# A change to a kernel

A Trainium2 kernel in Tile. Each change is traced through the code before it is run; then its result is given, and at the end why.

## The reference

~~~python
import numpy as np
import jax
import jax.numpy as jnp
def _softmax(x, axis=-1):
    return jax.nn.softmax(x, axis=axis)
def _gelu(x):
    return jax.nn.gelu(x, approximate=True)
def _silu(x):
    return jax.nn.silu(x)
def _sigmoid(x):
    return jax.nn.sigmoid(x)
def _layernorm(x, axis=-1, eps=1e-05):
    m = jnp.mean(x, axis=axis, keepdims=True)
    v = jnp.var(x, axis=axis, keepdims=True)
    return (x - m) / jnp.sqrt(v + eps)
def _scatter_add(tgt, idx, src, axis=0):
    return tgt.at[idx].add(src)
def _segment_sum(src, seg, n):
    return jax.ops.segment_sum(src, seg, n)
kernel_name = 'mk_prb_d1_jaxref_r4_2cd30c'
def setup_inputs(seed: int=0):
    np.random.seed(seed)
    _w = jnp.asarray
    def _L0_attn_setup():
        import jax, jax.numpy as jnp
        import numpy as np
        NUM_HEADS = 16
        HIDDEN = 256
        HEAD_DIM = HIDDEN // NUM_HEADS
        B, L = (1, 512)
        key = jax.random.key(seed)
        ks = jax.random.split(key, 5)
        scale = 1.0 / np.sqrt(HIDDEN)
        x = jax.random.normal(ks[0], (B, L, HIDDEN), dtype=jnp.float32)
        Wq = jax.random.normal(ks[1], (HIDDEN, HIDDEN), dtype=jnp.float32) * scale
        Wk = jax.random.normal(ks[2], (HIDDEN, HIDDEN), dtype=jnp.float32) * scale
        Wv = jax.random.normal(ks[3], (HIDDEN, HIDDEN), dtype=jnp.float32) * scale
        Wo = jax.random.normal(ks[4], (HIDDEN, HIDDEN), dtype=jnp.float32) * scale
        return {'x': x, 'Wq': Wq, 'Wk': Wk, 'Wv': Wv, 'Wo': Wo}
    _L0_attn_in = _L0_attn_setup()
    def _L0_ffn_setup():
        import jax, jax.numpy as jnp
        import numpy as np
        B, S, H, I, E, TOP_K = (1, 512, 256, 512, 8, 2)
        key = jax.random.key(seed)
        ks = jax.random.split(key, 6)
        x = jax.random.normal(ks[0], (B, S, H), dtype=jnp.float32)
        Wr = jax.random.normal(ks[1], (H, E), dtype=jnp.float32) * (1.0 / np.sqrt(H))
        br = jnp.zeros((E,), dtype=jnp.float32)
        W1 = jax.random.normal(ks[2], (E, H, I), dtype=jnp.float32) * (1.0 / np.sqrt(H))
        W3 = jax.random.normal(ks[3], (E, H, I), dtype=jnp.float32) * (1.0 / np.sqrt(H))
        W2 = jax.random.normal(ks[4], (E, I, H), dtype=jnp.float32) * (1.0 / np.sqrt(I))
        return {'x': x, 'Wr': Wr, 'br': br, 'W1': W1, 'W3': W3, 'W2': W2}
    _L0_ffn_in = _L0_ffn_setup()
    _d = {'L0_attn_x': _L0_attn_in['x'], 'L0_attn_Wq': _L0_attn_in['Wq'], 'L0_attn_Wk': _L0_attn_in['Wk'], 'L0_attn_Wv': _L0_attn_in['Wv'], 'L0_attn_Wo': _L0_attn_in['Wo'], 'L0_ffn_Wr': _L0_ffn_in['Wr'], 'L0_ffn_br': _L0_ffn_in['br'], 'L0_ffn_W1': _L0_ffn_in['W1'], 'L0_ffn_W3': _L0_ffn_in['W3'], 'L0_ffn_W2': _L0_ffn_in['W2']}
    _x0 = _d['L0_attn_x']
    _d['L0_attn_x'] = jax.random.normal(jax.random.fold_in(jax.random.key(seed), 1), (8, 1024, 256), dtype=_x0.dtype)
    del _x0
    return _d
def reference(L0_attn_x, L0_attn_Wq, L0_attn_Wk, L0_attn_Wv, L0_attn_Wo, L0_ffn_Wr, L0_ffn_br, L0_ffn_W1, L0_ffn_W3, L0_ffn_W2):
    def _L0_attn_ref(x, Wq, Wk, Wv, Wo):
        import jax, jax.numpy as jnp
        import numpy as np
        NUM_HEADS = 16
        HIDDEN = 256
        HEAD_DIM = HIDDEN // NUM_HEADS
        B, L = (1, 512)
        Bx, Lx, _ = x.shape
        q = (x @ Wq.T).reshape(Bx, Lx, NUM_HEADS, HEAD_DIM)
        k = (x @ Wk.T).reshape(Bx, Lx, NUM_HEADS, HEAD_DIM)
        v = (x @ Wv.T).reshape(Bx, Lx, NUM_HEADS, HEAD_DIM)
        q = jax.nn.elu(q) + 1.0
        k = jax.nn.elu(k) + 1.0
        kv = jnp.einsum('blhd,blhe->blhde', k, v)
        kv_cumsum = jnp.cumsum(kv, axis=1)
        k_cumsum = jnp.cumsum(k, axis=1)
        out = jnp.einsum('blhd,blhde->blhe', q, kv_cumsum)
        denom = jnp.clip(jnp.einsum('blhd,blhd->blh', q, k_cumsum), 1e-06, None)
        out = out / denom[..., None]
        return out.reshape(Bx, Lx, HIDDEN) @ Wo.T
    def _L0_ffn_ref(x, Wr, br, W1, W3, W2):
        import jax, jax.numpy as jnp
        import numpy as np
        B, S, H, I, E, TOP_K = (1, 512, 256, 512, 8, 2)
        logits = jnp.einsum('bsh,he->bse', x, Wr) + br
        routing_weights, expert_indices = jax.lax.top_k(logits, TOP_K)
        routing_weights = jax.nn.softmax(routing_weights, axis=-1)
        c = jnp.sum(jax.nn.one_hot(expert_indices, E, dtype=x.dtype) * routing_weights[..., None], axis=-2)
        gate = jnp.einsum('bsh,ehi->besi', x, W1)
        up = jnp.einsum('bsh,ehi->besi', x, W3)
        h = jax.nn.silu(gate) * up
        y = jnp.einsum('besi,eih->besh', h, W2)
        out = jnp.einsum('bse,besh->bsh', c, y)
        return out
    x = L0_attn_x
    xn = _layernorm(x, axis=-1)
    x = x + _L0_attn_ref(xn, L0_attn_Wq, L0_attn_Wk, L0_attn_Wv, L0_attn_Wo) + _L0_ffn_ref(xn, L0_ffn_Wr, L0_ffn_br, L0_ffn_W1, L0_ffn_W3, L0_ffn_W2)
    return x
~~~

## The kernel

This version passes the check below.

~~~python
from contextlib import ExitStack
import concourse.bass as bass
import concourse.tile as tile
from concourse import mybir
from concourse._compat import with_exitstack
from concourse.masks import make_identity
F32 = mybir.dt.float32
I32 = mybir.dt.int32
AF = mybir.ActivationFunctionType
ALU = mybir.AluOpType
AX = mybir.AxisListType
P = 128
HEADS = 16
HD = 16
HALF = P // HD
PAIR = 2 * HD
EPS_NORM = 1e-5
EPS_DEN = 1e-6
@with_exitstack
def tile_attention_moe(
    ctx: ExitStack,
    tc: tile.TileContext,
    x: bass.AP,
    wqT: bass.AP,
    wkT: bass.AP,
    wvT: bass.AP,
    woT: bass.AP,
    wr: bass.AP,
    br: bass.AP,
    w1: bass.AP,
    w3: bass.AP,
    w2: bass.AP,
    out: bass.AP,
):
    nc = tc.nc
    B, L, H = x.shape
    E, _, I = w1.shape
    KC = H // P
    IC = I // P
    TB = 512
    NCH = TB // P
    N = B * L
    NBLK = N // TB
    BLK_PER_SEQ = L // TB
    NT = N // P
    NS = 2 * NT
    assert NS == P
    NF = NS + E - 1
    NFP = NF + 1
    xf = x.flatten_outer_dims().rearrange("(t c p) h -> t p c h", p=P, c=NCH)
    of = out.flatten_outer_dims().rearrange("(t c p) h -> t p c h", p=P, c=NCH)
    const = ctx.enter_context(tc.tile_pool(name="const", bufs=1))
    dram = ctx.enter_context(tc.tile_pool(name="dram", bufs=1, space=bass.MemoryType.DRAM))
    xpool = ctx.enter_context(tc.tile_pool(name="xpool", bufs=3))
    one = ctx.enter_context(tc.tile_pool(name="one", bufs=1))
    two = ctx.enter_context(tc.tile_pool(name="two", bufs=2))
    three = ctx.enter_context(tc.tile_pool(name="three", bufs=3))
    four = ctx.enter_context(tc.tile_pool(name="four", bufs=4))
    ps_mm = ctx.enter_context(tc.tile_pool(name="ps_mm", bufs=4, space=bass.MemoryType.PSUM))
    ps_y = ctx.enter_context(tc.tile_pool(name="ps_y", bufs=2, space=bass.MemoryType.PSUM))
    ps_t = ctx.enter_context(tc.tile_pool(name="ps_t", bufs=2, space=bass.MemoryType.PSUM))
    xn_d = dram.tile([N, H], F32, name="xn_d")
    xnT_d = dram.tile([NBLK, P, KC * TB], F32, name="xnT_d")
    base_d = dram.tile([NBLK, P, NCH * H], F32, name="base_d")
    y_d = dram.tile([2 * N + P, H], F32, name="y_d")
    xn_f = xn_d.rearrange("(t c p) h -> t p c h", p=P, c=NCH)
    y_f = y_d[0 : 2 * N, :].rearrange("(j t c p) h -> j t p c h", p=P, c=NCH, j=2)
    def load_x(t, name="xb"):
        xb = xpool.tile([P, NCH, H], F32, tag="xb", name=f"{name}{t}")
        nc.sync.dma_start(out=xb, in_=xf[t])
        return xb
    xbs = {t: load_x(t) for t in range(2)}
    wq_sb = const.tile([P, KC, H], F32, name="wq_sb")
    wkv_sb = const.tile([P, KC, 2, H], F32, name="wkv_sb")
    wo_sb = const.tile([P, KC, H], F32, name="wo_sb")
    wr_sb = const.tile([P, KC, E], F32, name="wr_sb")
    br_sb = const.tile([P, E], F32, name="br_sb")
    nc.scalar.dma_start(out=wr_sb, in_=wr.rearrange("(k p) e -> p k e", p=P))
    nc.scalar.dma_start(out=br_sb, in_=br.partition_broadcast(P))
    nc.scalar.dma_start(out=wq_sb, in_=wqT.rearrange("(k p) o -> p k o", p=P))
    nc.scalar.dma_start(out=wkv_sb[:, :, 0, :], in_=wkT.rearrange("(k p) o -> p k o", p=P))
    nc.scalar.dma_start(out=wkv_sb[:, :, 1, :], in_=wvT.rearrange("(k p) o -> p k o", p=P))
    nc.scalar.dma_start(out=wo_sb, in_=woT.rearrange("(k p) o -> p k o", p=P))
    w13_sb = const.tile([P, E * 2 * KC * I], F32, name="w13_sb")
    w2_sb = const.tile([P, E * IC * H], F32, name="w2_sb")
    w13_v = w13_sb.rearrange("p (e s k i) -> p e s k i", e=E, s=2, k=KC)
    w2_v = w2_sb.rearrange("p (e c h) -> p e c h", e=E, c=IC)
    def load_expert(e):
        nc.scalar.dma_start(out=w13_v[:, e, 0], in_=w1[e].rearrange("(k p) i -> p k i", p=P))
        nc.scalar.dma_start(out=w13_v[:, e, 1], in_=w3[e].rearrange("(k p) i -> p k i", p=P))
        nc.scalar.dma_start(out=w2_v[:, e], in_=w2[e].rearrange("(c p) h -> p c h", p=P))
    ident = const.tile([P, P], F32, name="ident")
    make_identity(nc, ident)
    causal = const.tile([P, P], F32, name="causal")
    nc.gpsimd.memset(causal, 1.0)
    nc.gpsimd.affine_select(
        out=causal, in_=causal, pattern=[[1, P]], compare_op=ALU.is_ge,
        fill=0.0, base=0, channel_multiplier=-1,
    )
    before = const.tile([P, P], F32, name="before")
    nc.gpsimd.memset(before, 1.0)
    nc.gpsimd.affine_select(
        out=before, in_=before, pattern=[[1, P]], compare_op=ALU.is_ge,
        fill=0.0, base=-1, channel_multiplier=-1,
    )
    ones = const.tile([P, P], F32, name="ones")
    nc.gpsimd.memset(ones, 1.0)
    own = const.tile([P, HALF], F32, name="own")
    nc.gpsimd.memset(own, 1.0)
    nc.gpsimd.affine_select(
        out=own, in_=own, pattern=[[-HD, HALF]], compare_op=ALU.is_ge,
        fill=0.0, base=0, channel_multiplier=1,
    )
    nc.gpsimd.affine_select(
        out=own, in_=own, pattern=[[HD, HALF]], compare_op=ALU.is_ge,
        fill=0.0, base=HD - 1, channel_multiplier=-1,
    )
    def iota(name, n, step, base, mult):
        it = const.tile([P, n], F32, name=name)
        nc.gpsimd.iota(
            it, pattern=[[step, n]], base=base, channel_multiplier=mult,
            allow_small_or_imprecise_dtypes=True,
        )
        return it
    cols = iota("cols", NFP, 1, 0, 0)
    desc = iota("desc", E, -1, E, 0)
    spare = iota("spare", 1, 0, 2 * N + 1, 1)
    ids = iota("ids", NS, P, 1, 1)
    neg_half = const.tile([P, NCH], F32, name="neg_half")
    nc.gpsimd.memset(neg_half, -0.5)
    own4 = const.tile([P, 4], F32, name="own4")
    nc.vector.tensor_tensor(own4, own[:, 0:4], own[:, 4:8], ALU.add)
    heads = const.tile([P, P], F32, name="heads")
    nc.vector.tensor_copy(
        heads.rearrange("p (h d) -> p h d", d=HD), own.unsqueeze(2).to_broadcast([P, HALF, HD])
    )
    va = const.tile([P, NCH, HALF, 2, PAIR], F32, name="va")
    nc.gpsimd.memset(va, 0.0)
    causal_b = causal.unsqueeze(1).to_broadcast([P, 4, P])
    own_q = own4.unsqueeze(2).to_broadcast([P, 4, P])
    heads_b = heads.unsqueeze(1).to_broadcast([P, KC, P])
    lg_all = const.tile([P, NT, E], F32, name="lg_all")
    def norm_route(t, xb):
        st = two.tile([P, NCH, 6], F32, tag="st", name="st")
        mv = two.tile([P, NCH, 2], F32, tag="mv", name="mv")
        for c in range(NCH):
            nc.vector.bn_stats(st[:, c, :], xb[:, c, :])
            nc.vector.bn_aggr(mv[:, c, :], st[:, c, :])
        ve = two.tile([P, NCH], F32, tag="ve", name="ve")
        nc.vector.tensor_scalar(ve, mv[:, :, 1], EPS_NORM, None, ALU.add)
        rstd = two.tile([P, NCH], F32, tag="rstd", name="rstd")
        nc.gpsimd.tensor_tensor(rstd, ve, neg_half, ALU.pow)
        xn = two.tile([P, NCH, H], F32, tag="big", name="xn")
        for c in range(NCH):
            nc.vector.tensor_scalar(
                xn[:, c, :], xb[:, c, :], mv[:, c, 0:1], rstd[:, c : c + 1],
                ALU.subtract, ALU.mult,
            )
        nc.sync.dma_start(out=xn_f[t], in_=xn)
        xnT = two.tile([P, KC, TB], F32, tag="xnT", name="xnT")
        for k in range(KC):
            tp = ps_t.tile([P, TB], F32, tag="t", name="tp")
            for c in range(NCH):
                nc.tensor.transpose(
                    tp[:, bass.ts(c, P)], xn[:, c, bass.ts(k, P)], ident
                )
            nc.scalar.copy(xnT[:, k, :], tp)
        nc.sync.dma_start(out=xnT_d[t], in_=xnT.rearrange("p k l -> p (k l)"))
        lg_ps = ps_y.tile([P, NCH, E], F32, tag="y", name="lg_ps")
        for c in range(NCH):
            for k in range(KC):
                nc.tensor.matmul(
                    lg_ps[:, c, :], lhsT=xnT[:, k, bass.ts(c, P)], rhs=wr_sb[:, k, :],
                    start=(k == 0), stop=(k == KC - 1),
                )
        nc.vector.tensor_tensor(
            lg_all[:, bass.ts(t, NCH), :], lg_ps,
            br_sb.unsqueeze(1).to_broadcast([P, NCH, E]), ALU.add,
        )
    for t in range(NBLK):
        norm_route(t, xbs.pop(t))
        if t + 2 < NBLK:
            xbs[t + 2] = load_x(t + 2)
        if t % 2:
            load_expert(t // 2)
    def big(name):
        return two.tile([P, NS, E], F32, tag="big", name=name)
    hit = big("hit")
    desc_b = desc.unsqueeze(1).to_broadcast([P, NT, E])
    best = const.tile([P, 2, NT], F32, name="best")
    cand = big("cand")
    lg = lg_all
    for j in range(2):
        nc.vector.tensor_reduce(best[:, j], lg, op=ALU.max, axis=AX.X)
        same = cand[:, bass.ts(j, NT), :]
        nc.vector.tensor_tensor(
            same, lg, best[:, j].unsqueeze(2).to_broadcast([P, NT, E]), ALU.is_equal
        )
        nc.vector.tensor_tensor(same, same, desc_b, ALU.mult)
        first = two.tile([P, NT], F32, tag="first", name="first")
        nc.vector.tensor_reduce(first, same, op=ALU.max, axis=AX.X)
        nc.vector.tensor_tensor(
            hit[:, bass.ts(j, NT), :], desc_b, first.unsqueeze(2).to_broadcast([P, NT, E]),
            ALU.is_equal,
        )
        if j == 0:
            rest = two.tile([P, NT, E], F32, tag="act", name="rest")
            nc.vector.scalar_tensor_tensor(
                rest.rearrange("p t e -> p (t e)"),
                hit[:, 0:NT, :].rearrange("p t e -> p (t e)"), -3.0e38,
                lg.rearrange("p t e -> p (t e)"), ALU.mult, ALU.add,
            )
            lg = rest
    wt = const.tile([P, 2, NT], F32, name="wt")
    diff = two.tile([P, NT], F32, tag="first", name="diff")
    nc.vector.tensor_tensor(diff, best[:, 1], best[:, 0], ALU.subtract)
    ed = two.tile([P, NT], F32, tag="first", name="ed")
    nc.scalar.activation(ed, diff, AF.Exp)
    den2 = two.tile([P, NT], F32, tag="den2", name="den2")
    nc.vector.tensor_scalar(den2, ed, 1.0, None, ALU.add)
    nc.vector.reciprocal(wt[:, 0], den2)
    nc.vector.tensor_tensor(wt[:, 1], ed, wt[:, 0], ALU.mult)
    tot_ps = ps_y.tile([P, E], F32, tag="y", name="tot_ps")
    for e in range(E):
        nc.tensor.matmul(
            tot_ps[:, e : e + 1], lhsT=hit[:, :, e], rhs=ones[:, 0:1], start=True, stop=True
        )
    tot = one.tile([P, E], F32, tag="tot", name="tot")
    nc.vector.tensor_copy(tot, tot_ps)
    size_ps = ps_y.tile([P, E], F32, tag="y", name="size_ps")
    nc.tensor.matmul(size_ps, lhsT=ones, rhs=tot, start=True, stop=True)
    tiles_i = one.tile([P, E], I32, tag="tiles_i", name="tiles_i")
    nc.vector.tensor_scalar(tiles_i, size_ps, float(P - 1), None, ALU.add)
    nc.vector.tensor_scalar(tiles_i, tiles_i, 7, None, ALU.arith_shift_right)
    upto = const.tile([P, E], F32, name="upto")
    nc.vector.tensor_copy(upto, tiles_i)
    size_t = one.tile([P, E], F32, tag="size_t", name="size_t")
    nc.vector.tensor_copy(size_t, tiles_i)
    for e in range(1, E):
        nc.vector.tensor_tensor(
            upto[:, e : e + 1], upto[:, e - 1 : e], size_t[:, e : e + 1], ALU.add
        )
    start_at = one.tile([P, E], F32, tag="start_at", name="start_at")
    nc.vector.tensor_tensor(start_at, upto, size_t, ALU.subtract)
    nc.vector.tensor_scalar(start_at, start_at, float(P), None, ALU.mult)
    past = big("past")
    te = one.tile([P, NS + E], F32, tag="te", name="te")
    for a, b in ((0, NS), (NS, NFP)):
        n = b - a
        nc.vector.tensor_tensor(
            past[0:1, 0:n, :], cols[0:1, a:b].unsqueeze(2).to_broadcast([1, n, E]),
            upto[0:1, :].unsqueeze(1).to_broadcast([1, n, E]), ALU.is_ge,
        )
        nc.vector.tensor_reduce(te[0:1, a:b], past[0:1, 0:n, :], op=ALU.add, axis=AX.X)
    te_i = const.tile([P, NS + E], I32, name="te_i")
    nc.vector.tensor_scalar(te_i[0:1, 0:NFP], te[0:1, 0:NFP], float(E - 1), None, ALU.min)
    earlier = big("earlier")
    nc.vector.tensor_tensor(
        earlier, before.unsqueeze(2).to_broadcast([P, NS, E]),
        tot.unsqueeze(1).to_broadcast([P, NS, E]), ALU.mult,
    )
    place = one.tile([P, NS], F32, tag="s0", name="place")
    for s in range(2):
        part = bass.ts(s, NT)
        pos_ps = ps_mm.tile([P, NT, E], F32, tag="mm", name="pos_ps")
        flat = pos_ps.rearrange("p t e -> p (t e)")
        nc.tensor.matmul(
            flat, lhsT=before, rhs=hit[:, part, :].rearrange("p t e -> p (t e)"),
            start=True, stop=False,
        )
        nc.tensor.matmul(
            flat, lhsT=ones, rhs=earlier[:, part, :].rearrange("p t e -> p (t e)"),
            start=False, stop=True,
        )
        pos = two.tile([P, NT, E], F32, tag="act", name="pos")
        nc.vector.tensor_tensor(
            pos, pos_ps, start_at.unsqueeze(1).to_broadcast([P, NT, E]), ALU.add
        )
        nc.vector.tensor_tensor(pos, pos, hit[:, part, :], ALU.mult)
        nc.vector.tensor_reduce(place[:, part], pos, op=ALU.add, axis=AX.X)
    place_i = one.tile([P, NS], I32, tag="s1", name="place_i")
    nc.vector.tensor_copy(place_i, place)
    lo_i = one.tile([P, NS], I32, tag="s0", name="lo_i")
    nc.vector.tensor_scalar(lo_i, place_i, P - 1, None, ALU.bitwise_and)
    hi_i = one.tile([P, NS], I32, tag="s2", name="hi_i")
    nc.vector.tensor_scalar(hi_i, place_i, 7, None, ALU.arith_shift_right)
    lo = const.tile([P, NS], F32, name="lo")
    nc.vector.tensor_copy(lo, lo_i)
    hi = const.tile([P, NS], F32, name="hi")
    nc.vector.tensor_copy(hi, hi_i)
    def elu1(dst, z, n):
        neg = two.tile([P, TB], F32, tag="neg", name="neg")
        nc.scalar.activation(neg[:, :n], z, AF.Relu, scale=-1.0)
        nc.scalar.activation(neg[:, :n], neg[:, :n], AF.Exp, scale=-1.0)
        nc.vector.scalar_tensor_tensor(dst, z, 0.0, neg[:, :n], ALU.max, ALU.add)
    def own_v(c, a, b):
        pairs = va[:, c, a:b].rearrange("p g s d -> p g (s d)")
        return pairs.rearrange("p g (q d) -> p g q d", d=HD)[:, :, 0:4:3, :]
    sums = [None]
    def project(t, xnT):
        qT = one.tile([P, KC, TB], F32, tag="qT", name="qT")
        for o in range(KC):
            z = ps_mm.tile([P, TB], F32, tag="mm", name="zq")
            for k in range(KC):
                nc.tensor.matmul(
                    z, lhsT=wq_sb[:, k, bass.ts(o, P)], rhs=xnT[:, k, :],
                    start=(k == 0), stop=(k == KC - 1),
                )
            elu1(qT[:, o, :], z, TB)
        kn = one.tile([P, NCH, H], F32, tag="kn", name="kn")
        for c in range(NCH):
            z = ps_mm.tile([P, 2, H], F32, tag="mm", name="zkv")
            for k in range(KC):
                nc.tensor.matmul(
                    z.rearrange("p a h -> p (a h)"),
                    lhsT=xnT[:, k, bass.ts(c, P)],
                    rhs=wkv_sb[:, k].rearrange("p a h -> p (a h)"),
                    start=(k == 0), stop=(k == KC - 1),
                )
            elu1(kn[:, c, :], z[:, 0, :], H)
            nc.scalar.copy(
                own_v(c, 0, HALF), z[:, 1, :].rearrange("p (g s d) -> p g s d", d=HD, s=2)
            )
        kT = one.tile([P, KC, TB], F32, tag="kT", name="kT")
        upto_t = two.tile([P, KC], F32, tag="upto_t", name="upto_t")
        rden = one.tile([P, KC, TB], F32, tag="rden", name="rden")
        fresh = t % BLK_PER_SEQ == 0
        for o in range(KC):
            tp = ps_t.tile([P, TB], F32, tag="t", name="tp")
            for c in range(NCH):
                nc.tensor.transpose(
                    tp[:, bass.ts(c, P)], kn[:, c, bass.ts(o, P)], ident
                )
            nc.scalar.copy(kT[:, o, :], tp)
            ksum = two.tile([P, TB], F32, tag="neg", name="ksum")
            nc.vector.tensor_tensor_scan(
                ksum, ones[:, 0:1].to_broadcast([P, TB]), kT[:, o, :],
                0.0 if fresh else sums[0][:, o : o + 1], ALU.mult, ALU.add,
            )
            nc.vector.tensor_copy(upto_t[:, o : o + 1], ksum[:, TB - 1 : TB])
            nc.vector.tensor_tensor(ksum, qT[:, o, :], ksum, ALU.mult)
            den = ps_mm.tile([P, TB], F32, tag="mm", name="den")
            nc.tensor.matmul(den, lhsT=heads, rhs=ksum, start=True, stop=True)
            nc.vector.tensor_scalar(rden[:, o, :], den, EPS_DEN, None, ALU.max)
            nc.vector.reciprocal(rden[:, o, :], rden[:, o, :])
        sums[0] = upto_t
        return qT, kT, kn, rden
    state = [None]
    def scores(c, qT, kT, kn, first, last):
        span = bass.ts(c, P)
        s_sb = []
        for hh in range(KC):
            qm = two.tile([P, 4, P], F32, tag="qm", name="qm")
            nc.gpsimd.tensor_tensor(
                qm, qT[:, hh, span].unsqueeze(1).to_broadcast([P, 4, P]), own_q, ALU.mult
            )
            for g in range(2):
                rows = slice(64 * g, 64 * g + 64)
                s_ps = ps_mm.tile([P, 4, P], F32, tag="mm", name="s_ps")
                nc.tensor.matmul(
                    s_ps.rearrange("p h l -> p (h l)"), lhsT=kT[rows, hh, span],
                    rhs=qm[rows].rearrange("p h l -> p (h l)"), start=True, stop=True,
                )
                sm = four.tile([P, 4, P], F32, tag="s_sb", name="s_sb")
                nc.vector.tensor_tensor(sm, s_ps, causal_b, ALU.mult)
                s_sb.append(sm)
        before_c = state[0]
        if not last:
            kv_ps = ps_t.tile([P, KC, P], F32, tag="t", name="kv_ps")
            for hh in range(KC):
                nc.tensor.matmul(
                    kv_ps[:, hh, :], lhsT=kn[:, c, bass.ts(hh, P)],
                    rhs=own_v(c, 4 * hh, 4 * hh + 4), start=True, stop=True,
                )
            new = three.tile([P, KC, P], F32, tag="kv", name="kv")
            nc.vector.tensor_tensor(new, kv_ps, heads_b, ALU.mult)
            if not first:
                nc.vector.tensor_tensor(new, new, before_c, ALU.add)
            state[0] = new
        return s_sb, before_c
    def attend(c, xb, s_sb, before_c, qT, rden, first):
        span = bass.ts(c, P)
        o_ps = ps_t.tile([P, KC, P], F32, tag="t", name="o_ps")
        if not first:
            for hh in range(KC):
                nc.tensor.matmul(
                    o_ps[:, hh, :], lhsT=before_c[:, hh, :], rhs=qT[:, hh, span],
                    start=(hh == 0), stop=False, skip_group_check=True,
                )
        for hh in range(KC):
            for par in range(2):
                for r in range(4):
                    h = 2 * r + par
                    nc.tensor.matmul(
                        o_ps[32 * r : 32 * r + 32, hh, :],
                        lhsT=va[:, c, 4 * hh + r, par, :],
                        rhs=s_sb[2 * hh + h // 4][:, h % 4, :],
                        start=(first and par == 0), stop=(par == 1), skip_group_check=True,
                    )
        oT = two.tile([P, KC, P], F32, tag="oT", name="oT")
        nc.vector.tensor_tensor(oT, o_ps, rden[:, :, span], ALU.mult)
        a_ps = ps_y.tile([P, H], F32, tag="y", name="a_ps")
        for hh in range(2):
            nc.tensor.matmul(
                a_ps, lhsT=oT[:, hh, :], rhs=wo_sb[:, hh, :],
                start=(hh == 0), stop=(hh == 1),
            )
        nc.vector.tensor_tensor(xb[:, c, :], a_ps, xb[:, c, :], ALU.add)
    def attention_steps(t, done):
        xb = load_x(t, "xa")
        xnT = two.tile([P, KC, TB], F32, tag="xnT", name="xnT")
        nc.sync.dma_start(out=xnT.rearrange("p k l -> p (k l)"), in_=xnT_d[t])
        qT, kT, kn, rden = project(t, xnT)
        yield
        for c in range(NCH):
            first = t % BLK_PER_SEQ == 0 and c == 0
            last = t % BLK_PER_SEQ == BLK_PER_SEQ - 1 and c == NCH - 1
            parts = scores(c, qT, kT, kn, first, last)
            yield
            attend(c, xb, *parts, qT, rden, first)
            if c == NCH - 1:
                done(t, xb)
            yield
    def keep(t, xb):
        nc.sync.dma_start(out=base_d[t], in_=xb.rearrange("p c h -> p (c h)"))
    def ffn_front(j):
        xg = three.tile([P, H], F32, tag="xg", name="xg")
        nc.gpsimd.indirect_dma_start(
            out=xg, out_offset=None, in_=xn_d[:, :],
            in_offset=bass.IndirectOffsetOnAxis(ap=src_i[:, j : j + 1], axis=0),
        )
        e = nc.values_load(
            te_i[0:1, j : j + 1], engines=[mybir.EngineType.PE], min_val=0, max_val=E - 1,
            skip_runtime_bounds_check_because="a minimum with E - 1 of a count",
        )
        tp = ps_t.tile([P, KC, P], F32, tag="t", name="xg_t")
        for k in range(KC):
            nc.tensor.transpose(tp[:, k, :], xg[:, bass.ts(k, P)], ident)
        xgT = two.tile([P, KC, P], F32, tag="xgT", name="xgT")
        nc.scalar.copy(xgT, tp)
        gu = []
        for s in range(2):
            ps = ps_mm.tile([P, I], F32, tag="mm", name="gu_ps")
            for k in range(KC):
                nc.tensor.matmul(
                    ps, lhsT=xgT[:, k, :],
                    rhs=w13_sb[:, bass.ds(e * (2 * KC * I) + (s * KC + k) * I, I)],
                    start=(k == 0), stop=(k == KC - 1),
                )
            gu.append(ps)
        act = two.tile([P, I], F32, tag="act", name="act")
        nc.scalar.activation(act, gu[0], AF.Silu)
        nc.vector.tensor_tensor(act, gu[1], act, ALU.mult)
        return j, e, act
    def ffn_back(j, e, h):
        tp = ps_t.tile([P, IC, P], F32, tag="t", name="h_t")
        for i in range(IC):
            nc.tensor.transpose(tp[:, i, :], h[:, bass.ts(i, P)], ident)
        hT = two.tile([P, IC, P], F32, tag="hT", name="hT")
        nc.scalar.copy(hT, tp)
        y_ps = ps_y.tile([P, H], F32, tag="y", name="y_ps")
        for i in range(IC):
            nc.tensor.matmul(
                y_ps, lhsT=hT[:, i, :], rhs=w2_sb[:, bass.ds(e * (IC * H) + i * H, H)],
                start=(i == 0), stop=(i == IC - 1),
            )
        y = three.tile([P, H], F32, tag="y", name="y")
        nc.vector.tensor_copy(y, y_ps)
        nc.gpsimd.indirect_dma_start(
            out=y_d[:, :],
            out_offset=bass.IndirectOffsetOnAxis(ap=dst_i[:, j : j + 1], axis=0),
            in_=y, in_offset=None,
        )
    def combine(t, xb):
        for j in range(2):
            y = two.tile([P, NCH, H], F32, tag="big", name="yc")
            nc.sync.dma_start(out=y, in_=y_f[j, t])
            for c in range(NCH):
                T = t * NCH + c
                nc.vector.scalar_tensor_tensor(
                    xb[:, c, :], y[:, c, :], wt[:, j, T : T + 1], xb[:, c, :],
                    ALU.mult, ALU.add,
                )
        nc.sync.dma_start(out=of[t], in_=xb)
    def fetch_combine(t):
        xb = xpool.tile([P, NCH, H], F32, tag="xb", name="xc")
        nc.sync.dma_start(out=xb.rearrange("p c h -> p (c h)"), in_=base_d[t])
        combine(t, xb)
    steps = attention_steps(0, keep)
    sm_ps = ps_y.tile([P, NFP], F32, tag="y", name="sm_ps")
    for T in range(NS):
        if T % 15 == 0:
            next(steps)
        row = three.tile([P, P], F32, tag="xg", name="row")
        nc.gpsimd.tensor_scalar(row, cols[:, 0:P], lo[:, T : T + 1], None, ALU.is_equal)
        col = three.tile([P, NFP], F32, tag="y", name="col")
        nc.vector.tensor_scalar(
            col, cols, hi[:, T : T + 1], ids[:, T : T + 1], ALU.is_equal, ALU.mult
        )
        nc.tensor.matmul(sm_ps, lhsT=row, rhs=col, start=(T == 0), stop=(T == NS - 1))
    for _ in steps:
        pass
    slot = one.tile([P, NFP], F32, tag="s0", name="slot")
    nc.vector.tensor_scalar(slot, sm_ps, -1.0, None, ALU.add)
    dst_f = one.tile([P, NFP], F32, tag="s1", name="dst_f")
    nc.vector.tensor_scalar(dst_f, slot, 0.0, spare[:, 0:1], ALU.is_lt, ALU.mult)
    dst_i = const.tile([P, NFP], I32, name="dst_i")
    nc.vector.tensor_tensor(dst_i, dst_f, slot, ALU.add)
    src_f = one.tile([P, NFP], F32, tag="s2", name="src_f")
    nc.vector.tensor_scalar(src_f, slot, float(N), -float(N), ALU.is_ge, ALU.mult)
    nc.vector.tensor_tensor(src_f, src_f, slot, ALU.add)
    src_i = const.tile([P, NFP], I32, name="src_i")
    nc.vector.tensor_scalar(src_i, src_f, 0.0, None, ALU.max)
    LAST = 3
    STEPS = 1 + 2 * NCH
    held = {}
    todo = [
        (t, k) for t in range(1, NBLK - LAST) for k in range(STEPS)
    ]
    made = 0
    waiting = None
    for n, (t, k) in enumerate(todo):
        if k == 0:
            steps = attention_steps(t, keep)
        next(steps)
        if k == STEPS - 1:
            for _ in steps:
                pass
        while made < NF and made < (n + 1) * NF / len(todo):
            new = ffn_front(made)
            if waiting:
                ffn_back(*waiting)
            waiting = new
            made += 1
    ffn_back(*waiting)
    fetched = 0
    for t in range(NBLK - LAST, NBLK):
        steps = attention_steps(t, combine)
        for k in range(STEPS):
            next(steps)
            n = (t - NBLK + LAST) * STEPS + k + 1
            while fetched < NBLK - LAST and fetched < n * (NBLK - LAST) / 15:
                fetch_combine(fetched)
                fetched += 1
        for _ in steps:
            pass
_OUT = ((8, 1024, 256), "float32")
def kernel(**inputs):
    import numpy as _np
    import concourse.bacc as _bacc
    import concourse.tile as _tile
    from concourse import mybir as _mybir
    from concourse.bass_utils import run_bass_kernel_spmd as _run
    given = {
        "x": inputs["L0_attn_x"],
        "wqT": _np.asarray(inputs["L0_attn_Wq"]).T,
        "wkT": _np.asarray(inputs["L0_attn_Wk"]).T,
        "wvT": _np.asarray(inputs["L0_attn_Wv"]).T,
        "woT": _np.asarray(inputs["L0_attn_Wo"]).T,
        "wr": inputs["L0_ffn_Wr"],
        "br": inputs["L0_ffn_br"],
        "w1": inputs["L0_ffn_W1"],
        "w3": inputs["L0_ffn_W3"],
        "w2": inputs["L0_ffn_W2"],
    }
    nc = _bacc.Bacc("TRN2", target_bir_lowering=False, num_devices=1)
    arrays, args = {}, []
    for name, a in given.items():
        a = _np.ascontiguousarray(a)
        arrays[f"in_{name}_dram"] = a
        args.append(nc.dram_tensor(f"in_{name}_dram", a.shape, _mybir.dt.from_np(a.dtype), kind="ExternalInput").ap())
    shape, dtype = _OUT
    args.append(nc.dram_tensor("out_0_dram", shape, _mybir.dt.from_np(_np.dtype(dtype)), kind="ExternalOutput").ap())
    with _tile.TileContext(nc) as tc:
        tile_attention_moe(tc, *args)
    r = _run(nc, [arrays], core_ids=[0])
    return r.results[0]["out_0_dram"]
~~~

## The check

Each version is built for the chip and then run in the instruction-level simulator with its race detector on. The run must end, and the outputs must be finite and agree with the reference within bounds. A version can fail by a data race, a semaphore race, a deadlock, NaN or inf, wrong values, a read of memory that it has not written, or a refusal by the build. The simulator fills memory that was never written with NaN and refuses most reads of bytes that still belong to an earlier tile. Tile gives a tile its slot at its first write; tiles of one tag take their slots in the order in which the code first writes them, while other ready work may be reordered; a deadlock over slots is found when the kernel is built.

## Change 1, to the kernel above

~~~diff
--- before.py
+++ after.py
@@ -47,29 +47,30 @@
     assert NS == P
     NF = NS + E - 1
     NFP = NF + 1
+    ROW = H + 2
     xf = x.flatten_outer_dims().rearrange("(t c p) h -> t p c h", p=P, c=NCH)
     of = out.flatten_outer_dims().rearrange("(t c p) h -> t p c h", p=P, c=NCH)
     const = ctx.enter_context(tc.tile_pool(name="const", bufs=1))
     dram = ctx.enter_context(tc.tile_pool(name="dram", bufs=1, space=bass.MemoryType.DRAM))
     xpool = ctx.enter_context(tc.tile_pool(name="xpool", bufs=3))
     one = ctx.enter_context(tc.tile_pool(name="one", bufs=1))
+    big = ctx.enter_context(tc.tile_pool(name="big", bufs=1))
     two = ctx.enter_context(tc.tile_pool(name="two", bufs=2))
     three = ctx.enter_context(tc.tile_pool(name="three", bufs=3))
     four = ctx.enter_context(tc.tile_pool(name="four", bufs=4))
     ps_mm = ctx.enter_context(tc.tile_pool(name="ps_mm", bufs=4, space=bass.MemoryType.PSUM))
     ps_y = ctx.enter_context(tc.tile_pool(name="ps_y", bufs=2, space=bass.MemoryType.PSUM))
     ps_t = ctx.enter_context(tc.tile_pool(name="ps_t", bufs=2, space=bass.MemoryType.PSUM))
-    xn_d = dram.tile([N, H], F32, name="xn_d")
+    xs_d = dram.tile([NF * P + P, ROW], F32, name="xs_d")
+    acc_d = dram.tile([N + P, H], F32, name="acc_d")
     xnT_d = dram.tile([NBLK, P, KC * TB], F32, name="xnT_d")
-    base_d = dram.tile([NBLK, P, NCH * H], F32, name="base_d")
-    y_d = dram.tile([2 * N + P, H], F32, name="y_d")
-    xn_f = xn_d.rearrange("(t c p) h -> t p c h", p=P, c=NCH)
-    y_f = y_d[0 : 2 * N, :].rearrange("(j t c p) h -> j t p c h", p=P, c=NCH, j=2)
-    def load_x(t, name="xb"):
+    acc_f = acc_d[0:N, :].rearrange("(t c p) h -> t p c h", p=P, c=NCH)
+    slots_f = xs_d[N * 2 : NF * P, :].rearrange("(s p) w -> p s w", p=P)
+    def load_x(t, source, name="xb"):
         xb = xpool.tile([P, NCH, H], F32, tag="xb", name=f"{name}{t}")
-        nc.sync.dma_start(out=xb, in_=xf[t])
+        nc.sync.dma_start(out=xb, in_=source[t])
         return xb
-    xbs = {t: load_x(t) for t in range(2)}
+    xbs = {t: load_x(t, xf) for t in range(2)}
     wq_sb = const.tile([P, KC, H], F32, name="wq_sb")
     wkv_sb = const.tile([P, KC, 2, H], F32, name="wkv_sb")
     wo_sb = const.tile([P, KC, H], F32, name="wo_sb")
@@ -81,14 +82,9 @@
     nc.scalar.dma_start(out=wkv_sb[:, :, 0, :], in_=wkT.rearrange("(k p) o -> p k o", p=P))
     nc.scalar.dma_start(out=wkv_sb[:, :, 1, :], in_=wvT.rearrange("(k p) o -> p k o", p=P))
     nc.scalar.dma_start(out=wo_sb, in_=woT.rearrange("(k p) o -> p k o", p=P))
-    w13_sb = const.tile([P, E * 2 * KC * I], F32, name="w13_sb")
+    xn_all = big.tile([P, NT, ROW], F32, tag="w13", name="xn_all")
     w2_sb = const.tile([P, E * IC * H], F32, name="w2_sb")
-    w13_v = w13_sb.rearrange("p (e s k i) -> p e s k i", e=E, s=2, k=KC)
     w2_v = w2_sb.rearrange("p (e c h) -> p e c h", e=E, c=IC)
-    def load_expert(e):
-        nc.scalar.dma_start(out=w13_v[:, e, 0], in_=w1[e].rearrange("(k p) i -> p k i", p=P))
-        nc.scalar.dma_start(out=w13_v[:, e, 1], in_=w3[e].rearrange("(k p) i -> p k i", p=P))
-        nc.scalar.dma_start(out=w2_v[:, e], in_=w2[e].rearrange("(c p) h -> p c h", p=P))
     ident = const.tile([P, P], F32, name="ident")
     make_identity(nc, ident)
     causal = const.tile([P, P], F32, name="causal")
@@ -124,8 +120,15 @@
         return it
     cols = iota("cols", NFP, 1, 0, 0)
     desc = iota("desc", E, -1, E, 0)
-    spare = iota("spare", 1, 0, 2 * N + 1, 1)
-    ids = iota("ids", NS, P, 1, 1)
+    number = const.tile([P, NT], I32, name="number")
+    nc.gpsimd.iota(number, pattern=[[P, NT]], base=0, channel_multiplier=1)
+    row = iota("row", 1, 0, 0, 1)
+    beyond = iota("beyond", 1, 0, NF * P, 1)
+    empty = const.tile([P, ROW], F32, name="empty")
+    nc.gpsimd.memset(empty, 0.0)
+    nc.gpsimd.iota(empty.bitcast(I32)[:, H + 1 : ROW], pattern=[[0, 1]], base=N, channel_multiplier=1)
+    nc.scalar.dma_start(out=slots_f, in_=empty.unsqueeze(1).to_broadcast([P, E - 1, ROW]))
+    nc.scalar.dma_start(out=acc_d[N : N + P, :], in_=empty[:, 0:H])
     neg_half = const.tile([P, NCH], F32, name="neg_half")
     nc.gpsimd.memset(neg_half, -0.5)
     own4 = const.tile([P, 4], F32, name="own4")
@@ -150,13 +153,12 @@
         nc.vector.tensor_scalar(ve, mv[:, :, 1], EPS_NORM, None, ALU.add)
         rstd = two.tile([P, NCH], F32, tag="rstd", name="rstd")
         nc.gpsimd.tensor_tensor(rstd, ve, neg_half, ALU.pow)
-        xn = two.tile([P, NCH, H], F32, tag="big", name="xn")
+        xn = xn_all[:, bass.ts(t, NCH), :]
         for c in range(NCH):
             nc.vector.tensor_scalar(
-                xn[:, c, :], xb[:, c, :], mv[:, c, 0:1], rstd[:, c : c + 1],
+                xn[:, c, 0:H], xb[:, c, :], mv[:, c, 0:1], rstd[:, c : c + 1],
                 ALU.subtract, ALU.mult,
             )
-        nc.sync.dma_start(out=xn_f[t], in_=xn)
         xnT = two.tile([P, KC, TB], F32, tag="xnT", name="xnT")
         for k in range(KC):
             tp = ps_t.tile([P, TB], F32, tag="t", name="tp")
@@ -165,7 +167,7 @@
                     tp[:, bass.ts(c, P)], xn[:, c, bass.ts(k, P)], ident
                 )
             nc.scalar.copy(xnT[:, k, :], tp)
-        nc.sync.dma_start(out=xnT_d[t], in_=xnT.rearrange("p k l -> p (k l)"))
+        nc.scalar.dma_start(out=xnT_d[t], in_=xnT.rearrange("p k l -> p (k l)"))
         lg_ps = ps_y.tile([P, NCH, E], F32, tag="y", name="lg_ps")
         for c in range(NCH):
             for k in range(KC):
@@ -180,15 +182,13 @@
     for t in range(NBLK):
         norm_route(t, xbs.pop(t))
         if t + 2 < NBLK:
-            xbs[t + 2] = load_x(t + 2)
-        if t % 2:
-            load_expert(t // 2)
-    def big(name):
+            xbs[t + 2] = load_x(t + 2, xf)
+    def full(name):
         return two.tile([P, NS, E], F32, tag="big", name=name)
-    hit = big("hit")
+    hit = full("hit")
     desc_b = desc.unsqueeze(1).to_broadcast([P, NT, E])
     best = const.tile([P, 2, NT], F32, name="best")
-    cand = big("cand")
+    cand = full("cand")
     lg = lg_all
     for j in range(2):
         nc.vector.tensor_reduce(best[:, j], lg, op=ALU.max, axis=AX.X)
@@ -243,7 +243,7 @@
     start_at = one.tile([P, E], F32, tag="start_at", name="start_at")
     nc.vector.tensor_tensor(start_at, upto, size_t, ALU.subtract)
     nc.vector.tensor_scalar(start_at, start_at, float(P), None, ALU.mult)
-    past = big("past")
+    past = full("past")
     te = one.tile([P, NS + E], F32, tag="te", name="te")
     for a, b in ((0, NS), (NS, NFP)):
         n = b - a
@@ -254,7 +254,7 @@
         nc.vector.tensor_reduce(te[0:1, a:b], past[0:1, 0:n, :], op=ALU.add, axis=AX.X)
     te_i = const.tile([P, NS + E], I32, name="te_i")
     nc.vector.tensor_scalar(te_i[0:1, 0:NFP], te[0:1, 0:NFP], float(E - 1), None, ALU.min)
-    earlier = big("earlier")
+    earlier = full("earlier")
     nc.vector.tensor_tensor(
         earlier, before.unsqueeze(2).to_broadcast([P, NS, E]),
         tot.unsqueeze(1).to_broadcast([P, NS, E]), ALU.mult,
@@ -278,16 +278,31 @@
         )
         nc.vector.tensor_tensor(pos, pos, hit[:, part, :], ALU.mult)
         nc.vector.tensor_reduce(place[:, part], pos, op=ALU.add, axis=AX.X)
-    place_i = one.tile([P, NS], I32, tag="s1", name="place_i")
+    place_i = const.tile([P, NS], I32, name="place_i")
     nc.vector.tensor_copy(place_i, place)
-    lo_i = one.tile([P, NS], I32, tag="s0", name="lo_i")
-    nc.vector.tensor_scalar(lo_i, place_i, P - 1, None, ALU.bitwise_and)
-    hi_i = one.tile([P, NS], I32, tag="s2", name="hi_i")
-    nc.vector.tensor_scalar(hi_i, place_i, 7, None, ALU.arith_shift_right)
-    lo = const.tile([P, NS], F32, name="lo")
-    nc.vector.tensor_copy(lo, lo_i)
-    hi = const.tile([P, NS], F32, name="hi")
-    nc.vector.tensor_copy(hi, hi_i)
+    end = one.tile([P, E], F32, tag="end", name="end")
+    nc.vector.tensor_tensor(end, start_at, size_ps, ALU.add)
+    limit = one.tile([P, E], F32, tag="limit", name="limit")
+    nc.vector.tensor_scalar(limit, upto, float(P), None, ALU.mult)
+    fill = one.tile([P, E], F32, tag="fill", name="fill")
+    nc.vector.tensor_scalar(fill, end, row[:, 0:1], None, ALU.add)
+    over = one.tile([P, E], F32, tag="over", name="over")
+    nc.vector.tensor_tensor(over, fill, limit, ALU.is_ge)
+    rest_s = one.tile([P, E], F32, tag="rest_s", name="rest_s")
+    nc.vector.tensor_scalar(rest_s, fill, -1.0, beyond[:, 0:1], ALU.mult, ALU.add)
+    nc.vector.tensor_tensor(rest_s, rest_s, over, ALU.mult)
+    fill_i = const.tile([P, E], I32, name="fill_i")
+    nc.vector.tensor_tensor(fill_i, fill, rest_s, ALU.add)
+    nc.vector.tensor_copy(xn_all.bitcast(I32)[:, :, H + 1], number)
+    def to_slots(index, rows):
+        nc.gpsimd.indirect_dma_start(
+            out=xs_d[:, :], out_offset=bass.IndirectOffsetOnAxis(ap=index, axis=0),
+            in_=rows, in_offset=None,
+        )
+    def place_tokens(j, T):
+        if T % 16 == 0:
+            nc.vector.tensor_copy(xn_all[:, T : T + 16, H], wt[:, j, T : T + 16])
+        to_slots(place_i[:, j * NT + T : j * NT + T + 1], xn_all[:, T, :])
     def elu1(dst, z, n):
         neg = two.tile([P, TB], F32, tag="neg", name="neg")
         nc.scalar.activation(neg[:, :n], z, AF.Relu, scale=-1.0)
@@ -378,7 +393,7 @@
                 nc.vector.tensor_tensor(new, new, before_c, ALU.add)
             state[0] = new
         return s_sb, before_c
-    def attend(c, xb, s_sb, before_c, qT, rden, first):
+    def attend(c, xb, added, s_sb, before_c, qT, rden, first):
         span = bass.ts(c, P)
         o_ps = ps_t.tile([P, KC, P], F32, tag="t", name="o_ps")
         if not first:
@@ -405,45 +420,58 @@
                 a_ps, lhsT=oT[:, hh, :], rhs=wo_sb[:, hh, :],
                 start=(hh == 0), stop=(hh == 1),
             )
-        nc.vector.tensor_tensor(xb[:, c, :], a_ps, xb[:, c, :], ALU.add)
-    def attention_steps(t, done):
-        xb = load_x(t, "xa")
+        if added:
+            nc.vector.tensor_tensor(xb[:, c, :], a_ps, xb[:, c, :], ALU.add)
+        else:
+            nc.vector.tensor_copy(xb[:, c, :], a_ps)
+    def attention_steps(t, source, done):
+        xb = None
         xnT = two.tile([P, KC, TB], F32, tag="xnT", name="xnT")
         nc.sync.dma_start(out=xnT.rearrange("p k l -> p (k l)"), in_=xnT_d[t])
         qT, kT, kn, rden = project(t, xnT)
         yield
+        if source is not None:
+            xb = load_x(t, source, "xa")
+        else:
+            xb = xpool.tile([P, NCH, H], F32, tag="xb", name=f"at{t}")
         for c in range(NCH):
             first = t % BLK_PER_SEQ == 0 and c == 0
             last = t % BLK_PER_SEQ == BLK_PER_SEQ - 1 and c == NCH - 1
             parts = scores(c, qT, kT, kn, first, last)
             yield
-            attend(c, xb, *parts, qT, rden, first)
+            attend(c, xb, source is not None, *parts, qT, rden, first)
             if c == NCH - 1:
                 done(t, xb)
             yield
     def keep(t, xb):
-        nc.sync.dma_start(out=base_d[t], in_=xb.rearrange("p c h -> p (c h)"))
-    def ffn_front(j):
-        xg = three.tile([P, H], F32, tag="xg", name="xg")
-        nc.gpsimd.indirect_dma_start(
-            out=xg, out_offset=None, in_=xn_d[:, :],
-            in_offset=bass.IndirectOffsetOnAxis(ap=src_i[:, j : j + 1], axis=0),
-        )
+        nc.sync.dma_start(out=acc_f[t], in_=xb)
+    def accumulate(t, at):
+        nc.gpsimd.dma_start(out=acc_f[t], in_=at, accum_op=ALU.add)
+    def finish(t, xb):
+        nc.sync.dma_start(out=of[t], in_=xb)
+    xg = {}
+    xgT = {}
+    hs = {}
+    def ffn_load(j):
+        xg[j] = four.tile([P, ROW], F32, tag="xg", name="xg")
+        nc.sync.dma_start(out=xg[j], in_=xs_d[bass.ts(j, P), :])
+    def ffn_turn(j):
+        tp = ps_t.tile([P, KC, P], F32, tag="t", name="xg_t")
+        for k in range(KC):
+            nc.tensor.transpose(tp[:, k, :], xg[j][:, bass.ts(k, P)], ident)
+        xgT[j] = two.tile([P, KC, P], F32, tag="xgT", name="xgT")
+        nc.scalar.copy(xgT[j], tp)
+    def ffn_hidden(j):
         e = nc.values_load(
             te_i[0:1, j : j + 1], engines=[mybir.EngineType.PE], min_val=0, max_val=E - 1,
             skip_runtime_bounds_check_because="a minimum with E - 1 of a count",
         )
-        tp = ps_t.tile([P, KC, P], F32, tag="t", name="xg_t")
-        for k in range(KC):
-            nc.tensor.transpose(tp[:, k, :], xg[:, bass.ts(k, P)], ident)
-        xgT = two.tile([P, KC, P], F32, tag="xgT", name="xgT")
-        nc.scalar.copy(xgT, tp)
         gu = []
         for s in range(2):
             ps = ps_mm.tile([P, I], F32, tag="mm", name="gu_ps")
             for k in range(KC):
                 nc.tensor.matmul(
-                    ps, lhsT=xgT[:, k, :],
+                    ps, lhsT=xgT[j][:, k, :],
                     rhs=w13_sb[:, bass.ds(e * (2 * KC * I) + (s * KC + k) * I, I)],
                     start=(k == 0), stop=(k == KC - 1),
                 )
@@ -451,13 +479,17 @@
         act = two.tile([P, I], F32, tag="act", name="act")
         nc.scalar.activation(act, gu[0], AF.Silu)
         nc.vector.tensor_tensor(act, gu[1], act, ALU.mult)
-        return j, e, act
-    def ffn_back(j, e, h):
+        hs[j] = e, act
+    def ffn_turn_hidden(j):
+        e, act = hs[j]
         tp = ps_t.tile([P, IC, P], F32, tag="t", name="h_t")
         for i in range(IC):
-            nc.tensor.transpose(tp[:, i, :], h[:, bass.ts(i, P)], ident)
+            nc.tensor.transpose(tp[:, i, :], act[:, bass.ts(i, P)], ident)
         hT = two.tile([P, IC, P], F32, tag="hT", name="hT")
         nc.scalar.copy(hT, tp)
+        hs[j] = e, hT
+    def ffn_out(j):
+        e, hT = hs.pop(j)
         y_ps = ps_y.tile([P, H], F32, tag="y", name="y_ps")
         for i in range(IC):
             nc.tensor.matmul(
@@ -465,85 +497,68 @@
                 start=(i == 0), stop=(i == IC - 1),
             )
         y = three.tile([P, H], F32, tag="y", name="y")
-        nc.vector.tensor_copy(y, y_ps)
+        tokens = xg.pop(j)
+        nc.vector.tensor_scalar(y, y_ps, tokens[:, H : H + 1], None, ALU.mult)
         nc.gpsimd.indirect_dma_start(
-            out=y_d[:, :],
-            out_offset=bass.IndirectOffsetOnAxis(ap=dst_i[:, j : j + 1], axis=0),
-            in_=y, in_offset=None,
-        )
-    def combine(t, xb):
-        for j in range(2):
-            y = two.tile([P, NCH, H], F32, tag="big", name="yc")
-            nc.sync.dma_start(out=y, in_=y_f[j, t])
-            for c in range(NCH):
-                T = t * NCH + c
-                nc.vector.scalar_tensor_tensor(
-                    xb[:, c, :], y[:, c, :], wt[:, j, T : T + 1], xb[:, c, :],
-                    ALU.mult, ALU.add,
-                )
-        nc.sync.dma_start(out=of[t], in_=xb)
-    def fetch_combine(t):
-        xb = xpool.tile([P, NCH, H], F32, tag="xb", name="xc")
-        nc.sync.dma_start(out=xb.rearrange("p c h -> p (c h)"), in_=base_d[t])
-        combine(t, xb)
-    steps = attention_steps(0, keep)
-    sm_ps = ps_y.tile([P, NFP], F32, tag="y", name="sm_ps")
-    for T in range(NS):
-        if T % 15 == 0:
-            next(steps)
-        row = three.tile([P, P], F32, tag="xg", name="row")
-        nc.gpsimd.tensor_scalar(row, cols[:, 0:P], lo[:, T : T + 1], None, ALU.is_equal)
-        col = three.tile([P, NFP], F32, tag="y", name="col")
-        nc.vector.tensor_scalar(
-            col, cols, hi[:, T : T + 1], ids[:, T : T + 1], ALU.is_equal, ALU.mult
-        )
-        nc.tensor.matmul(sm_ps, lhsT=row, rhs=col, start=(T == 0), stop=(T == NS - 1))
-    for _ in steps:
-        pass
-    slot = one.tile([P, NFP], F32, tag="s0", name="slot")
-    nc.vector.tensor_scalar(slot, sm_ps, -1.0, None, ALU.add)
-    dst_f = one.tile([P, NFP], F32, tag="s1", name="dst_f")
-    nc.vector.tensor_scalar(dst_f, slot, 0.0, spare[:, 0:1], ALU.is_lt, ALU.mult)
-    dst_i = const.tile([P, NFP], I32, name="dst_i")
-    nc.vector.tensor_tensor(dst_i, dst_f, slot, ALU.add)
-    src_f = one.tile([P, NFP], F32, tag="s2", name="src_f")
-    nc.vector.tensor_scalar(src_f, slot, float(N), -float(N), ALU.is_ge, ALU.mult)
-    nc.vector.tensor_tensor(src_f, src_f, slot, ALU.add)
-    src_i = const.tile([P, NFP], I32, name="src_i")
-    nc.vector.tensor_scalar(src_i, src_f, 0.0, None, ALU.max)
-    LAST = 3
+            out=acc_d[:, :],
+            out_offset=bass.IndirectOffsetOnAxis(ap=tokens.bitcast(I32)[:, H + 1 : ROW], axis=0),
+            in_=y, in_offset=None, compute_op=ALU.add,
+        )
+    def ffn_step(j):
+        if j + 3 < NF:
+            ffn_load(j + 3)
+        if j < NF:
+            ffn_hidden(j)
+        if j + 1 < NF:
+            ffn_turn(j + 1)
+        if j > 0:
+            ffn_out(j - 1)
+        if j < NF:
+            ffn_turn_hidden(j)
+    FIRST, LAST = 10, 2
     STEPS = 1 + 2 * NCH
-    held = {}
-    todo = [
-        (t, k) for t in range(1, NBLK - LAST) for k in range(STEPS)
-    ]
+    for t in range(FIRST, NBLK - LAST):
+        nc.sync.dma_start(out=acc_f[t], in_=xf[t])
+    for e in range(E):
+        nc.sync.dma_start(out=w2_v[:, e], in_=w2[e].rearrange("(c p) h -> p c h", p=P))
+    for e in range(E):
+        to_slots(fill_i[:, e : e + 1], empty)
+    todo = [(j, T) for j in range(2) for T in range(NT)]
+    placed = n = 0
+    for t in range(FIRST):
+        for _ in attention_steps(t, xf, keep):
+            n += 1
+            while placed < NS and placed < n * NS / ((FIRST - 1) * STEPS):
+                place_tokens(*todo[placed])
+                placed += 1
+    w13_sb = big.tile([P, E * 2 * KC * I], F32, tag="w13", name="w13_sb")
+    w13_v = w13_sb.rearrange("p (e s k i) -> p e s k i", e=E, s=2, k=KC)
+    for e in range(E):
+        nc.scalar.dma_start(out=w13_v[:, e, 0], in_=w1[e].rearrange("(k p) i -> p k i", p=P))
+        nc.sync.dma_start(out=w13_v[:, e, 1], in_=w3[e].rearrange("(k p) i -> p k i", p=P))
+    for j in range(3):
+        ffn_load(j)
+    ffn_turn(0)
+    todo = [(t, k) for t in range(FIRST, NBLK - LAST) for k in range(STEPS)]
     made = 0
-    waiting = None
     for n, (t, k) in enumerate(todo):
         if k == 0:
-            steps = attention_steps(t, keep)
+            steps = attention_steps(t, None, accumulate)
         next(steps)
         if k == STEPS - 1:
             for _ in steps:
                 pass
         while made < NF and made < (n + 1) * NF / len(todo):
-            new = ffn_front(made)
-            if waiting:
-                ffn_back(*waiting)
-            waiting = new
+            ffn_step(made)
             made += 1
-    ffn_back(*waiting)
-    fetched = 0
+    ffn_step(NF)
+    copied = n = 0
     for t in range(NBLK - LAST, NBLK):
-        steps = attention_steps(t, combine)
-        for k in range(STEPS):
-            next(steps)
-            n = (t - NBLK + LAST) * STEPS + k + 1
-            while fetched < NBLK - LAST and fetched < n * (NBLK - LAST) / 15:
-                fetch_combine(fetched)
-                fetched += 1
-        for _ in steps:
-            pass
+        for _ in attention_steps(t, acc_f, finish):
+            n += 1
+            while copied < NBLK - LAST and copied < 2 * n:
+                nc.sync.dma_start(out=of[copied], in_=acc_f[copied])
+                copied += 1
 _OUT = ((8, 1024, 256), "float32")
 def kernel(**inputs):
     import numpy as _np
~~~

### Trace

1. The diff in order.
 - `ROW = H + 2` = 258. A new pool `big` (bufs=1, tag `w13`) holds `xn_all` and later `w13_sb`.
 - `xn_d`, `base_d` and `y_d` go. `xs_d` [17408, 258], `acc_d` [8320, 256], `acc_f` and `slots_f` arrive.
 - `load_x` takes a source, and `load_expert` goes.
 - `number`, `row`, `beyond` and `empty` are made; two DMAs from `empty` seed `slots_f` and `acc_d[N : N + P]`.
 - `norm_route` writes into `xn_all`, and the `xnT_d` store moves to the scalar queue.
 - `def big` becomes `full`.
 - `lo`/`hi` give way to `end`, `limit`, `fill`, `over`, `rest_s`, `fill_i`, `to_slots` and `place_tokens`.
 - `attention_steps` gets a source and `attend` the flag `added`, and `accumulate` and `finish` are added.
 - The FFN is split into five functions and ends in an accumulating scatter. The driver is rewritten with `FIRST, LAST = 10, 2`.

2. Constants. N = 8192, NBLK = 16, NT = 64, NS = 128, NF = 135, NFP = 136. `slots_f` covers rows 16384 to 17279, that is 7 tiles of 128, which matches `E - 1`. The broadcast source [128, 7, 258] has the same shape.

3. Does SBUF still fit? In bytes per partition, rounded to 32:
 - Added: `xn_all` 66048 over `w13_sb` 65536, +512; `xg` 4 x 1056 - 3 x 1024 = +1152; `empty` 1056; `place_i` 512; `number` 256; `row` and `beyond` 64; `fill_i` 32; the five small tiles 160. Total 3744.
 - Removed: `ids`, `lo`, `hi` 1536; `dst_i`, `src_i` 1088; tags `s1` and `s2` 1088; 32 of `s0`; `spare` 32. Total 3776.
 The footprint does not grow.

4. Does every row of `xs_d` that is read get written? `ffn_load(j)` reads rows 128j to 128j+127 for j = 0..134. The expert sizes sum to 16384, so at least 128 tiles are used; unused tiles have index 128 or more and lie in `slots_f`. In a used tile, tokens fill `start_at` to `end`, and `fill = end + p` covers the at most 127 rows up to `limit`. Where `fill >= limit`, the sum becomes `fill + (beyond - fill)` = 17280 + p, at most 17407, inside the 17408 rows. `size_ps` is still live when `end` reads it. Covered.

5. Are destinations unique within one accumulating scatter? The Trainium skill's DMA page says a repeated index in one accumulating DMA loses addends. A tile belongs to one expert, and a token's two experts differ, so token rows are distinct. Pad rows carry 8192 + p from distinct partitions of `empty`. All are distinct, with maximum 8319 in 8320 rows. Pad weight is 0, as column H of `empty` is.

6. Columns H and H+1 of `xn_all`: H+1 comes from `nc.vector.tensor_copy(xn_all.bitcast(I32)[:, :, H + 1], number)`, with values below 2^24, which stay exact. Column H is refilled for 16 chunks at T = 0, 16, 32, 48, for each j, before those rows scatter. At j = 1 the overwrite must follow the j = 0 scatters; both touch the same tracked tile, so a semaphore orders them. Transposes read `bass.ts(k, P)` for k = 0, 1, columns 0 to 255 only.

7. Can the single `w13` slot stick? `w13_sb` waits for the last reader of `xn_all`. `placed < n * 128 / 81` reaches 128 at n = 81, while ten blocks yield 90 times. All scatters precede the weight loads in the code, and none depends on them. The slot is freed.

8. Does `xg` with four slots deadlock? Loads 0, 1, 2 come first, and step 0 loads 3. Step 1 loads 4, which needs the slot of 0, last read by `ffn_out(0)` later in the same step. `ffn_out(0)` needs `hs[0]` and `xg[0]`, neither fed by load 4. Other ready work may pass the blocked load, so there is no cycle. `xgT` has j and j+1 live in two slots. `hs[j]` is built before `ffn_out(j)` pops it in step j+1, and `ffn_step(NF)` pops the last, 134.

9. New operands. `dma_start(..., accum_op=ALU.add)` is issued from GpSimd; the Trainium skill's DMA page ties accumulation to SWDGE, so it is on the right engine. `y` is a VectorE `tensor_scalar` with one PSUM input and a [P, 1] SBUF scalar. Both are legal. Overlapping accumulates on `acc_d` go through a tracked DRAM tile, so each follows the earlier one.

10. Who writes each block of `acc_d` before the first accumulate reads it? The scatter adds to every token's row, so all sixteen blocks need a seed holding x or x plus attention.
 - t = 0..9: `keep` writes `acc_f[t]` with `source=xf`, so x + attention.
 - t = 10..13: `for t in range(FIRST, NBLK - LAST)` is `range(10, 14)` and copies `xf[t]`; attention arrives later through `accumulate`.
 - rows 8192..8319: zeros from `empty`.
 - t = 14, 15, rows 7168 to 8191: is there another writer? `attention_steps(t, acc_f, finish)` loads `acc_f[t]` and `finish` writes `of[t]`; `accumulate` runs only for 10..13. No plain store names these rows.

11. Following those rows: each of tokens 7168 to 8191 is routed to two experts, so two scatters of `ffn_out` read, add and write its row. The first read meets DRAM that was never written, which the simulator fills with NaN, and NaN plus `y` is NaN. After `ffn_step(NF)`, `xb = load_x(t, source, "xa")` for t = 14 brings the NaN row into SBUF, `attend` adds `a_ps`, and `finish` stores it to `out`. Were the memory zero instead, the rows would still lack x, as `xf[14]` and `xf[15]` enter only the norm.

12. The remaining driver: final copies move `acc_f[0..13]` with `copied < 2 * n`, done at n = 7 of 18, after all scatters in the code. No second fault is seen there.

13. Forecast. Slots, indices and space close. The seeding loop stops at block 13, while the scatter and the last two attention blocks rely on blocks 14 and 15. This does not depend on the schedule. The accumulate is a read of unwritten DRAM, and it should show as NaN produced by the first addition into those rows and carried to the output; a report as an unwritten read is the nearest alternative.

Verdict before the run: it produces NaN or inf (chance of passing: 4 in 100).

### Result

The version produced NaN or inf.

~~~text
NonfiniteError: acc_d_88 has 131072 nan elements, 100%
~~~

## Trying a fix

Steps 10 and 11 found it. The message's `acc_d_88` is likely `acc_d`, and 131072 = 512 x 256 is one `acc_f[t]` block, fitting the load of block 14 rather than a 128-row scatter. The seeding loop must also cover blocks 14 and 15.

~~~diff
--- before.py
+++ after.py
@@ -518,5 +518,5 @@
     FIRST, LAST = 10, 2
     STEPS = 1 + 2 * NCH
-    for t in range(FIRST, NBLK - LAST):
+    for t in range(FIRST, NBLK):
         nc.sync.dma_start(out=acc_f[t], in_=xf[t])
     for e in range(E):
~~~

With `range(FIRST, NBLK)` the loop seeds blocks 10 to 15 with x before any scatter adds to them, so blocks 14 and 15 hold x plus both expert terms when `load_x` fetches them, and attention is added once. Two more DRAM copies take no tile space and are ordered by the tracked `acc_d`. The remaining risk is a later fault in the final blocks or in the comparison, which the NaN would have hidden. Chance of passing: 88 in 100.

The patched version passed the check.

The run confirms that a seed for blocks 14 and 15 closes the fault and that no second one stops the check; it does not show which access raised the message, and the patched version was not run on a chip. The patch cures: both blocks gain the x they lacked. It gives up no part of the change and costs two block copies. A separate loop over the last two blocks before the first `ffn_step` would also do.

## Why change 1 failed

The rule comes from the code: an accumulate adds to what its destination holds, so every block needs a plain write of its starting value first. The earlier kernel did not depend on this: `load_x(t, "xa")` brought x for every block, and `y_d` was written by a plain scatter. A chip would be harmed too (not run): whatever lay in `acc_d` would stand in for x.

The trace in hindsight. Step 10 decided it by listing the writers of each block, and step 11 followed the rows to the NaN. Step 13 foresaw NaN "produced by the first addition into those rows and carried to the output"; the run was likely stopped earlier, at the load, before `attend` and `finish`. The numbers of steps 3, 4 and 7 recount correctly: 3744 against 3776 bytes, top index 17407, 81 against 90 yields. The patched version keeps those lines, so the check accepted the `w13` slot, the `xg` slots and the accumulating DMA. Step 12 saw no second fault, and the passing run showed none.

To carry over. When a kernel changes from plain stores to DMAs that accumulate into a buffer, list for every block the plain write that seeds it before the first of them, and compare the rows seeded with all rows that the accumulating DMAs can reach.
